# A change to a kernel

A Trainium2 kernel in Tile for eight cores. Each change is traced through the code before it is run; then its result is given, and at the end why.

## The inputs

From the reference program:

~~~python
kernel_name = 'mk_seq_postln_d1_jaxref_r8_65c86a'
~~~

The reference program's inputs, by name, type and shape, before any split over the cores:

~~~text
L0_attn_hidden_states: bfloat16 [2, 512, 512]
L0_attn_in_proj_w: bfloat16 [18560, 512]
L0_attn_conv_w: bfloat16 [10240, 1, 4]
L0_attn_conv_b: bfloat16 [10240]
L0_attn_dt_bias: bfloat16 [128]
L0_attn_D: bfloat16 [128]
L0_attn_norm_w: bfloat16 [8192]
L0_attn_out_proj_w: bfloat16 [512, 8192]
L0_ffn_W_gate: bfloat16 [1376, 512]
L0_ffn_W_up: bfloat16 [1376, 512]
L0_ffn_W_down: bfloat16 [512, 1376]
~~~

## The kernel

This version passes the check below. Lines that stand in the diff are not repeated here, as marked.

~~~python
from contextlib import ExitStack
import concourse.bass as bass
from concourse import mybir
A = mybir.ActivationFunctionType
O = mybir.AluOpType
F32 = mybir.dt.float32
BF = mybir.dt.bfloat16
RG = [list(range(8))]
ALL = ("core_a", "core_b", "hbm")
def input_shard_spec():
    return {
        "L0_attn_dt_bias": (ALL,),
        "L0_attn_D": (ALL,),
        "L0_attn_norm_w": (ALL,),
        "L0_attn_out_proj_w": (None, ALL),
        "L0_ffn_W_gate": (ALL, None),
        "L0_ffn_W_up": (ALL, None),
        "L0_ffn_W_down": (ALL, None),
    }
def kernel(tc, ins, outs):
    nc = tc.nc
    X = ins["L0_attn_hidden_states"]
    W = ins["L0_attn_in_proj_w"]
    out = outs[0]
    pid = nc.sync.partition_id()
# ... lines 26 to 35 stand in the diff
        xn = ld.tile([128, 8, 512], BF, name="xn")
        Xf = X.rearrange("b t d -> (b t) d").rearrange("(c p) d -> p c d", p=128)
        for c in range(4):
            nc.sync.dma_start(out=xn[:, 2 * c : 2 * c + 2, :], in_=Xf[:, 2 * c : 2 * c + 2, :])
        wn = ld.tile([128, 18, 512], BF, name="wn")
        wdt = ld.tile([16, 512], BF, name="wdt")
        def wrows(eng, i0, n, row, p):
            eng.dma_start(
                out=wn[:, i0 : i0 + n, :],
                in_=W[bass.ds(p * (n * 128) + row, n * 128), :].rearrange("(j p) d -> p j d", p=128),
            )
        nc.scalar.dma_start(out=wdt[:], in_=W[bass.ds(apid * 16 + 18432, 16), :])
        wrows(nc.scalar, 8, 1, 16384, apid)
        wrows(nc.scalar, 9, 1, 17408, apid)
        for q in range(4):
            nc.scalar.dma_start(
                out=wn[:, 2 * q : 2 * q + 2, :],
                in_=W[bass.ds(apid * 1024 + (8192 + 256 * q), 256), :].rearrange("(j p) d -> p j d", p=128),
            )
        for q in range(2):
            nc.sync.dma_start(
                out=wn[:, 10 + 4 * q : 14 + 4 * q, :],
                in_=W[bass.ds(pid * 1024 + 512 * q, 512), :].rearrange("(j p) d -> p j d", p=128),
# ... lines 59 to 70 stand in the diff
        nc.sync.dma_start(out=hrow[:, 0:16], in_=ins["L0_attn_dt_bias"][:].unsqueeze(0))
        nc.sync.dma_start(out=hrow[:, 16:32], in_=ins["L0_attn_D"][:].unsqueeze(0))
        nwn = ld.tile([8, 128], BF, name="nwn")
        nc.sync.dma_start(out=nwn[:], in_=ins["L0_attn_norm_w"].rearrange("(j p) -> j p", p=128))
        won = ld.tile([128, 4, 1024], BF, name="won")
        nc.sync.dma_start(out=won[:], in_=ins["L0_attn_out_proj_w"].rearrange("(q p) c -> p q c", p=128))
        wgu = ld.tile([86, 2, 2, 512], BF, name="wgu")
        nc.scalar.dma_start(out=wgu[:, 0], in_=ins["L0_ffn_W_gate"].rearrange("(a p) d -> p a d", p=86))
        nc.scalar.dma_start(out=wgu[:, 1], in_=ins["L0_ffn_W_up"].rearrange("(a p) d -> p a d", p=86))
        wdn = ld.tile([64, 1376], BF, name="wdn")
        nc.scalar.dma_start(out=wdn[:], in_=ins["L0_ffn_W_down"][:, :])
        ones = cp.tile([128, 128], BF, name="ones")
        nc.vector.memset(ones[:], 1.0)
        ident = cp.tile([128, 128], BF, name="ident")
        nc.gpsimd.affine_select(out=ident[:], in_=ones[:], pattern=[[1, 128]], compare_op=O.is_equal, fill=0.0, base=0, channel_multiplier=-1)
        upper = cp.tile([128, 128], BF, name="upper")
        nc.gpsimd.affine_select(out=upper[:], in_=ones[:], pattern=[[1, 128]], compare_op=O.is_ge, fill=0.0, base=0, channel_multiplier=-1)
        strict = cp.tile([128, 128], BF, name="strict")
        nc.gpsimd.affine_select(out=strict[:], in_=ones[:], pattern=[[-1, 128]], compare_op=O.is_gt, fill=0.0, base=0, channel_multiplier=1)
        trirep = cp.tile([128, 128, 16], BF, name="trirep")
        nc.vector.tensor_copy(trirep[:], upper[:].unsqueeze(2).to_broadcast([128, 128, 16]))
        eps = cp.tile([128, 1], F32, name="eps")
        nc.vector.memset(eps[:], 1e-5)
        acol = cp.tile([128, 16], F32, name="acol")
        hi = cp.tile([128, 16], mybir.dt.int32, name="hi")
# ... lines 96 to 102 stand in the diff
        for c in range(0, 8, 2):
            p = ptr()
            for u in range(2):
                for k in range(4):
                    nc.tensor.transpose(p[:, k * 256 + u * 128 : k * 256 + u * 128 + 128], xn[:, c + u, k * 128 : (k + 1) * 128], ident[:])
            nc.vector.tensor_copy(xT[:, :, c * 128 : (c + 2) * 128], p[:].rearrange("p (k t) -> p k t", k=4))
        wT = cp.tile([128, 4, 2320], BF, name="wT")
        p = ptr()
        for k in range(4):
            nc.tensor.transpose(p[:, k * 16 : k * 16 + 16], wdt[:, k * 128 : (k + 1) * 128], ident[0:16, 0:16])
        nc.vector.tensor_copy(wT[:, :, 2304:2320], p[:, 0:64].rearrange("p (k t) -> p k t", k=4))
        def wtr(i, n, eng):
            p = ptr()
            for u in range(n):
                for k in range(4):
                    nc.tensor.transpose(p[:, k * (n * 128) + u * 128 : k * (n * 128) + u * 128 + 128], wn[:, i + u, k * 128 : (k + 1) * 128], ident[:])
            src = p[:, 0 : n * 512].rearrange("p (k t) -> p k t", k=4)
            dst = wT[:, :, i * 128 : (i + n) * 128]
            if eng == 0:
# ... lines 122 to 151 stand in the diff
                nc.tensor.matmul(pd[:, c * 16 : c * 16 + 16], xT[:, k, c * 128 : (c + 1) * 128], wT[:, k, 2304:2320], start=(k == 0), stop=(k == 3))
        z = cp.tile([128, 8, 16], F32, name="z")
        nc.vector.tensor_tensor(out=z[:], in0=pd[:, 0:128].rearrange("p (c h) -> p c h", c=8), in1=hb[:, 0:16].unsqueeze(1).to_broadcast([128, 8, 16]), op=O.add)
        na = cp.tile([128, 8, 16], F32, name="na")
        nc.scalar.activation(na[:], z[:], A.Abs)
        nc.scalar.activation(na[:], na[:], A.Exp, scale=-1.0)
        nc.scalar.activation(na[:], na[:], A.Ln, bias=1.0)
        dt = cp.tile([128, 8, 16], F32, name="dt")
        nc.vector.scalar_tensor_tensor(out=dt[:], in0=z[:], scalar=0.0, in1=na[:], op0=O.max, op1=O.add)
        nc.vector.tensor_scalar(out=dt[:], in0=dt[:], scalar1=0.001, scalar2=100.0, op0=O.max, op1=O.min)
        dA = cp.tile([128, 8, 16], F32, name="dA")
        nc.vector.tensor_tensor(out=dA[:], in0=dt[:], in1=acol[:].unsqueeze(1).to_broadcast([128, 8, 16]), op=O.mult)
        dAb = cp.tile([128, 8, 16], BF, name="dAb")
        nc.vector.tensor_copy(dAb[:], dA[:])
        dAl = cp.tile([128, 8, 16], BF, name="dAl")
        nc.vector.tensor_tensor(out=dAl[:], in0=dA[:], in1=dAb[:], op=O.subtract)
        pe = psa.tile([128, 512], F32, name="pe", tag="a")
        for i, m in enumerate((upper, strict, ones)):
            for q, r in enumerate((dAb, dAl)):
                nc.tensor.matmul(pe[:, i * 128 : i * 128 + 128], m[:], r[:].rearrange("p c h -> p (c h)"), start=(q == 0), stop=(q == 1))
        ex = cp.tile([128, 3, 8, 16], F32, name="ex")
        nc.scalar.activation(ex[:].rearrange("p i c h -> p (i c h)"), pe[:, 0:384], A.Exp)
        exb = cp.tile([128, 3, 8, 16], BF, name="exb")
        nc.vector.tensor_copy(exb[:], ex[:])
        dtb = cp.tile([128, 8, 16], BF, name="dtb")
        nc.vector.tensor_copy(dtb[:], dt[:])
        woT = cp.tile([128, 8, 512], BF, name="woT")
        nw = cp.tile([128, 8], F32, name="nw")
        WgT = cp.tile([128, 8, 1376], BF, name="WgT")
        WdT = cp.tile([128, 8, 11, 64], BF, name="WdT")
        def late_weights():
            pn = ptr()
            nc.tensor.transpose(pn[:, 0:8], nwn[:], ident[0:8, 0:8])
            nc.vector.tensor_copy(nw[:], pn[:, 0:8])
            for j in range(8):
                p = ptr()
# ... lines 188 to 201 stand in the diff
                n = 128 if f < 10 else 96
                nc.tensor.transpose(p[0:n, f * 64 : f * 64 + 64], wdn[:, f * 128 : f * 128 + n], ident[0:64, 0:64])
            nc.vector.tensor_copy(md[:, 0:10, :], p[:, 0:640].rearrange("p (f d) -> p f d", f=10))
            nc.vector.tensor_copy(md[0:96, 10, :], p[0:96, 640:704])
            with tc.collective(replica_groups=RG, shared_outs=[WgT[:], WdT[:]], sems=1) as cc:
                (s,) = cc.sems
                cc.remote_dma_broadcast_einops(
                    WgT[:].rearrange("p g (r f) -> p g r f", r=8), mg[:], remote_sem=s, repeat="R p g f -> S p g R f")
# ... lines 210 to 307 stand in the diff
            lv = wk.tile([128, 1], F32, name="lv")
# ... lines 309 to 410 stand in the diff
~~~

## The check

Each version is built for the chip and then run in the instruction-level simulator with its race detector on. The run must end, and the outputs must be finite and agree with the reference within bounds. A version can fail by a data race, a semaphore race, a deadlock, NaN or inf, wrong values, a read of memory that it has not written, or a refusal by the build. The simulator fills memory that was never written with NaN and refuses most reads of bytes that still belong to an earlier tile. Tile gives a tile its slot at its first write; tiles of one tag take their slots in the order in which the code first writes them, while other ready work may be reordered; a deadlock over slots is found when the kernel is built.

## Change 1, to the kernel above

~~~diff
--- before.py
+++ after.py
@@ -26,10 +26,12 @@
     apid = nc.scalar.partition_id()
     with (
         tc.sbuf_pool(name="const", bufs=1) as cp,
-        tc.sbuf_pool(name="act", bufs=4) as ap_,
+        tc.sbuf_pool(name="xpool", bufs=2) as xpool,
+        tc.sbuf_pool(name="act", bufs=3) as ap_,
         tc.psum_pool(name="psa", bufs=2) as psa,
         tc.psum_pool(name="psb", bufs=3) as psb,
         ExitStack() as stack,
+        tc.manual_schedule(engines={mybir.EngineType.PE, mybir.EngineType.Activation}),
     ):
         ldcm = tc.sbuf_pool(name="ld", bufs=1)
         ld = ldcm.__enter__()
@@ -59,12 +61,12 @@
             )
         CW = ins["L0_attn_conv_w"].rearrange("c o k -> c (o k)")
         CB = ins["L0_attn_conv_b"][:].unsqueeze(0)
-        cw = cp.tile([128, 10, 4], BF, name="cw")
+        cwn = ld.tile([40, 128], BF, name="cwn")
         cbr = cp.tile([1, 1280], BF, name="cbr")
         for (j0, n, row) in ((0, 8, 0), (8, 1, 8192), (9, 1, 9216)):
             nc.sync.dma_start(
-                out=cw[:, j0 : j0 + n, :],
-                in_=CW[bass.ds(pid * (n * 128) + row, n * 128), :].rearrange("(j p) k -> p j k", p=128),
+                out=cwn[j0 * 4 : (j0 + n) * 4, :],
+                in_=CW[bass.ds(pid * (n * 128) + row, n * 128), :].rearrange("(a c) k -> a (c k)", c=32),
             )
             nc.sync.dma_start(out=cbr[:, j0 * 128 : (j0 + n) * 128], in_=CB[:, bass.ds(pid * (n * 128) + row, n * 128)])
         hrow = cp.tile([1, 32], BF, name="hrow")
@@ -96,7 +98,9 @@
         nc.gpsimd.iota(hi[:], pattern=[[1, 16]], base=1, channel_multiplier=0)
         hf = cp.tile([128, 16], F32, name="hf")
         nc.vector.tensor_copy(hf[:], hi[:])
-        prow = cp.tile([1, 1], mybir.dt.int32, name="prow")
+        sel = cp.tile([128, 32], BF, name="sel")
+        nc.gpsimd.affine_select(out=sel[:], in_=ones[:, 0:32], pattern=[[-4, 32]], compare_op=O.is_ge, fill=0.0, base=0, channel_multiplier=1)
+        nc.gpsimd.affine_select(out=sel[:], in_=sel[:], pattern=[[4, 32]], compare_op=O.is_ge, fill=0.0, base=3, channel_multiplier=-1)
         def ptr(name="pt"):
             return psa.tile([128, 1024], BF, name=name, tag="a")
         xT = cp.tile([128, 4, 1024], BF, name="xT")
@@ -122,30 +126,19 @@
                 nc.vector.tensor_copy(dst, src)
             else:
                 nc.scalar.copy(dst, src)
-        for n_, i in enumerate((8, 0, 2, 4, 6, 10, 12, 14, 16)):
-            wtr(i, 2, n_ % 2)
-        dg = cp.tile([128, 10, 4, 128], BF, name="dg")
-        for j in range(10):
-            nc.gpsimd.tensor_tensor(
-                out=dg[:, j],
-                in0=ident[:].unsqueeze(1).to_broadcast([128, 4, 128]),
-                in1=cw[:, j].unsqueeze(2).to_broadcast([128, 4, 128]),
-                op=O.mult,
-            )
         ph = psa.tile([128, 512], F32, name="ph", tag="a")
         nc.tensor.matmul(ph[:, 0:32], ones[0:1, :], hrow[:], start=True, stop=True)
         hb = cp.tile([128, 32], F32, name="hb")
         nc.vector.tensor_copy(hb[:], ph[:, 0:32])
         Dbc = cp.tile([128, 16], BF, name="Dbc")
         nc.vector.tensor_copy(Dbc[:], ph[:, 16:32])
-        pidt = cp.tile([128, 1], F32, name="pidt")
-        pidi = cp.tile([128, 8], F32, name="pidi")
         vp = nc.vector.partition_id()
         iot = cp.tile([128, 8, 16], mybir.dt.int32, name="iot")
         nc.gpsimd.iota(iot[:], pattern=[[16, 8], [1, 16]], base=1, channel_multiplier=0)
         iof = cp.tile([128, 8, 16], F32, name="iof")
         nc.vector.tensor_copy(iof[:], iot[:])
         nc.vector.tensor_scalar(out=acol[:], in0=iof[:, bass.ds(vp, 1), :].rearrange("p a h -> p (a h)"), scalar1=-1.0, scalar2=None, op0=O.mult)
+        nc.scalar.preload_act_table_set("natural_log_exp_and_others")
         pd = psa.tile([128, 512], F32, name="pd", tag="a")
         for c in range(8):
             for k in range(4):
@@ -188,14 +181,14 @@
                 for q in range(4):
                     nc.tensor.transpose(p[:, q * 128 : (q + 1) * 128], won[:, q, j * 128 : (j + 1) * 128], ident[:])
                 nc.vector.tensor_scalar(out=woT[:, j, :], in0=p[:, 0:512], scalar1=nw[:, j : j + 1], scalar2=None, op0=O.mult)
-            mg = cp.tile([128, 8, 172], BF, name="mg")
+            mg = ld.tile([128, 8, 172], BF, name="mg")
             for g in range(2):
                 p = ptr()
                 for k in range(4):
                     for a in range(2):
                         nc.tensor.transpose(p[:, k * 172 + a * 86 : k * 172 + a * 86 + 86], wgu[:, g, a, k * 128 : (k + 1) * 128], ident[0:86, 0:86])
                 nc.vector.tensor_copy(mg[:, g * 4 : g * 4 + 4, :], p[:, 0:688].rearrange("p (k f) -> p k f", k=4))
-            md = cp.tile([128, 11, 64], BF, name="md")
+            md = ld.tile([128, 11, 64], BF, name="md")
             nc.vector.memset(md[:, 10, :], 0.0)
             p = ptr()
             for f in range(11):
@@ -210,98 +203,129 @@
                 cc.remote_dma_broadcast_einops(
                     WdT[:].rearrange("p r f d -> p r (f d)"), md[:].rearrange("p f d -> p (f d)"), remote_sem=s, repeat="R p f -> S p R f")
                 cc.wait_inc(s, 32, acquire=[WgT[:], WdT[:]])
-        xp = [cp.tile([128, 10, 515], BF, name="xp")] * 2
-        nc.gpsimd.memset(xp[0][:, :, 0:3], 0.0)
-        def inproj(b):
-            for n_, j in enumerate((8, 9, 0, 1, 2, 3, 4, 5, 6, 7)):
-                p = psa.tile([128, 512], F32, name="pi", tag="a")
-                for k in range(4):
-                    nc.tensor.matmul(p[:], wT[:, k, j * 128 : (j + 1) * 128], xT[:, k, b * 512 : (b + 1) * 512], start=(k == 0), stop=(k == 3))
-                nc.scalar.copy(xp[b][:, j, 3:515], p[:])
-        def front(b, c):
-            g = b * 4 + c
-            pg = psb.tile([128, 1024], F32, name="pg", tag="b")
+        pcw = ptr()
+        nc.tensor.transpose(pcw[:, 0:40], cwn[:], ident[0:40, 0:40])
+        cwT = cp.tile([128, 40], BF, name="cwT")
+        nc.vector.tensor_copy(cwT[:], pcw[:, 0:40])
+        Wd = cp.tile([128, 40, 32], BF, name="Wd")
+        nc.vector.tensor_tensor(out=Wd[:], in0=sel[:].unsqueeze(1).to_broadcast([128, 40, 32]), in1=cwT[:].unsqueeze(2).to_broadcast([128, 40, 32]), op=O.mult)
+        xps, xsh = {}, {}
+        def inproj(p, half):
+            if half == 0:
+                xps[p] = xpool.tile([128, 10, 259], BF, name="xp")
+                if p % 2 == 0:
+                    nc.gpsimd.memset(xps[p][:, :, 0:3], 0.0)
+                else:
+                    nc.gpsimd.tensor_copy(xps[p][:, :, 0:3], xps[p - 1][:, :, 256:259])
+            for j in ((8, 0, 2), (4, 6))[half]:
+                t = psa.tile([128, 512], F32, name="pi", tag="a")
+                for u in range(2):
+                    for k in range(4):
+                        nc.tensor.matmul(t[:, u * 256 : (u + 1) * 256], wT[:, k, (j + u) * 128 : (j + u + 1) * 128], xT[:, k, p * 256 : (p + 1) * 256], start=(k == 0), stop=(k == 3))
+                nc.vector.tensor_copy(xps[p][:, j : j + 2, 3:259], t[:].rearrange("p (u t) -> p u t", u=2))
+            if half == 1:
+                xsh[p] = xpool.tile([128, 10, 4, 256], BF, name="xsh")
+                for q in range(4):
+                    for k in range(4):
+                        nc.sync.dma_start(out=xsh[p][k:128:4, :, q, :], in_=xps[p][32 * q : 32 * q + 32, :, k : k + 256])
+        sgs, xss, bcs, bcTs, Ms, xdts, xDs, xdds, cbms, Rs = {}, {}, {}, {}, {}, {}, {}, {}, {}, {}
+        pgs, pxs, pbs, pys, psts, pyds, ygs, drs, ygTs = {}, {}, {}, {}, {}, {}, {}, {}, {}
+        prevs = {}
+        v3 = lambda t: t.rearrange("p (h d) -> p h d", h=16)
+        bcast = lambda t: t.unsqueeze(2).to_broadcast([128, 16, 64])
+        ok = lambda g: 0 <= g < 8
+        def gate(g):
+            pg = pgs[g] = psb.tile([128, 1024], F32, name="pg", tag="b")
             for n in range(2):
                 for k in range(4):
                     nc.tensor.matmul(pg[:, n * 512 : (n + 1) * 512], xT[:, k, g * 128 : (g + 1) * 128], wT[:, k, 1280 + n * 512 : 1280 + (n + 1) * 512], start=(k == 0), stop=(k == 3))
-            sg = ap_.tile([128, 1024], BF, name="sg")
-            nc.scalar.activation(sg[:], pg[:], A.Silu)
-            px = psb.tile([128, 1024], F32, name="px", tag="b")
+        def conv(g):
+            t0 = (g % 2) * 128
+            xv = xsh[g // 2]
+            px = pxs[g] = psb.tile([128, 1024], F32, name="px", tag="b")
+            pb = pbs[g] = psa.tile([128, 512], F32, name="pb", tag="a")
+            nc.tensor.matmul(pb[:, 0:256], ones[0:1, :], cbr[:, 1024:1280], start=True, stop=False)
             for n in range(2):
                 nc.tensor.matmul(px[:, n * 512 : (n + 1) * 512], ones[0:1, :], cbr[:, n * 512 : (n + 1) * 512], start=True, stop=False)
-            for j in range(8):
-                for k in range(4):
-                    nc.tensor.matmul(px[:, j * 128 : (j + 1) * 128], xp[b][:, j, c * 128 + k : c * 128 + k + 128], dg[:, j, k, :], start=False, stop=(j % 4 == 3 and k == 3))
-            xs = ap_.tile([128, 1024], BF, name="xs")
-            nc.scalar.activation(xs[:], px[:], A.Silu)
-            pb = psa.tile([128, 512], F32, name="pb", tag="a")
-            nc.tensor.matmul(pb[:, 0:256], ones[0:1, :], cbr[:, 1024:1280], start=True, stop=False)
-            for j in (8, 9):
-                for k in range(4):
-                    nc.tensor.matmul(pb[:, (j - 8) * 128 : (j - 7) * 128], xp[b][:, j, c * 128 + k : c * 128 + k + 128], dg[:, j, k, :], start=False, stop=(j == 9 and k == 3))
-            bc = ap_.tile([128, 256], BF, name="bc")
-            nc.scalar.activation(bc[:], pb[:, 0:256], A.Silu)
-            return sg, xs, bc
-        prev = [None]
-        def ssd(b, c, sg, xs, bc, snd):
-            g = b * 4 + c
-            v3 = lambda t: t.rearrange("p (h d) -> p h d", h=16)
-            bcast = lambda t: t.unsqueeze(2).to_broadcast([128, 16, 64])
-            pt = ptr()
-            for i in range(2):
-                nc.tensor.transpose(pt[:, i * 128 : (i + 1) * 128], bc[:, i * 128 : (i + 1) * 128], ident[:])
-            bcT = wk.tile([128, 256], BF, name="bcT")
-            nc.vector.tensor_copy(bcT[:], pt[:, 0:256])
-            pc = psa.tile([128, 512], F32, name="pc", tag="a")
-            nc.tensor.matmul(pc[:, 0:128], bcT[:, 0:128], bcT[:, 128:256], start=True, stop=True)
-            cbm = wk.tile([128, 128], BF, name="cbm")
-            nc.vector.tensor_tensor(out=cbm[:], in0=pc[:, 0:128], in1=upper[:], op=O.mult)
-            R = wk1.tile([128, 128, 16], BF, name="R")
-            nc.vector.tensor_tensor(out=R[:], in0=trirep[:], in1=dAb[:, g, :].unsqueeze(1).to_broadcast([128, 128, 16]), op=O.mult)
-            E = wk1.tile([128, 16, 128], BF, name="E")
+            for j in (8, 9, 0, 1, 2, 3, 4, 5, 6, 7):
+                for q in range(4):
+                    o_ = (px[:, j * 128 + q * 32 : j * 128 + q * 32 + 32] if j < 8 else pb[:, (j - 8) * 128 + q * 32 : (j - 8) * 128 + q * 32 + 32])
+                    nc.tensor.matmul(o_, xv[:, j, q, t0 : t0 + 128], Wd[:, j * 4 + q, :], start=False, stop=(q == 3 and j in (9, 3, 7)))
+        def silus(g):
+            sgs[g] = ap_.tile([128, 1024], BF, name="sg")
+            nc.scalar.activation(sgs[g][:], pgs.pop(g)[:], A.Silu)
+            bcs[g] = ap_.tile([128, 256], BF, name="bc")
+            nc.scalar.activation(bcs[g][:], pbs.pop(g)[:, 0:256], A.Silu)
+            xss[g] = ap_.tile([128, 1024], BF, name="xs", bufs=2)
+            nc.scalar.activation(xss[g][:], pxs.pop(g)[:], A.Silu)
+        def make_R(g):
+            Rs[g] = wk1.tile([128, 128, 16], BF, name="R")
+            nc.vector.tensor_tensor(out=Rs[g][:], in0=trirep[:], in1=dAb[:, g, :].unsqueeze(1).to_broadcast([128, 128, 16]), op=O.mult)
+        Es = {}
+        def seg(g):
+            Es[g] = wk1.tile([128, 16, 128], BF, name="E")
+            R = Rs.pop(g)
+            nc.scalar.preload_act_table_set("natural_log_exp_and_others")
             for i in range(2):
                 ps = psb.tile([128, 1024], F32, name="ps", tag="b")
                 for q in range(2):
                     l0 = i * 64 + q * 32
                     nc.tensor.matmul(ps[:, q * 512 : (q + 1) * 512], strict[:], R[:, l0 : l0 + 32, :].rearrange("p l h -> p (l h)"), start=True, stop=True)
-                nc.scalar.activation(E[:, :, i * 64 : (i + 1) * 64], ps[:].rearrange("p (l h) -> p h l", h=16), A.Exp)
-            M = wk.tile([128, 16, 128], BF, name="M")
-            nc.vector.tensor_tensor(out=M[:], in0=E[:], in1=cbm[:].unsqueeze(1).to_broadcast([128, 16, 128]), op=O.mult)
-            xdt = wk.tile([128, 1024], BF, name="xdt")
-            nc.gpsimd.tensor_tensor(out=v3(xdt[:]), in0=v3(xs[:]), in1=bcast(dtb[:, g, :]), op=O.mult)
-            xD = wk.tile([128, 1024], BF, name="xD")
-            nc.gpsimd.tensor_tensor(out=v3(xD[:]), in0=v3(xs[:]), in1=bcast(Dbc[:]), op=O.mult)
+                nc.scalar.activation(Es[g][:, :, i * 64 : (i + 1) * 64], ps[:].rearrange("p (l h) -> p h l", h=16), A.Exp)
+        def bctr(g):
+            pt = ptr()
+            for i in range(2):
+                nc.tensor.transpose(pt[:, i * 128 : (i + 1) * 128], bcs[g][:, i * 128 : (i + 1) * 128], ident[:])
+            bcTs[g] = wk.tile([128, 256], BF, name="bcT")
+            nc.vector.tensor_copy(bcTs[g][:], pt[:, 0:256])
+        def cbt(g):
+            pc = psa.tile([128, 512], F32, name="pc", tag="a")
+            nc.tensor.matmul(pc[:, 0:128], bcTs[g][:, 0:128], bcTs[g][:, 128:256], start=True, stop=True)
+            cbms[g] = wk.tile([128, 128], BF, name="cbm")
+            nc.vector.tensor_tensor(out=cbms[g][:], in0=pc[:, 0:128], in1=upper[:], op=O.mult)
+        def make_M(g):
+            Ms[g] = wk.tile([128, 16, 128], BF, name="M")
+            nc.vector.tensor_tensor(out=Ms[g][:], in0=Es.pop(g)[:], in1=cbms[g][:].unsqueeze(1).to_broadcast([128, 16, 128]), op=O.mult)
+        def pool_products(g):
+            xs = xss[g]
+            xdts[g] = wk.tile([128, 1024], BF, name="xdt")
+            nc.gpsimd.tensor_tensor(out=v3(xdts[g][:]), in0=v3(xs[:]), in1=bcast(dtb[:, g, :]), op=O.mult)
+            if g % 4 < 3:
+                xdds[g] = wk1.tile([128, 1024], BF, name="xdd")
+                nc.gpsimd.tensor_tensor(out=v3(xdds[g][:]), in0=v3(xdts[g][:]), in1=bcast(exb[:, 1, g, :]), op=O.mult)
+            xDs[g] = wk1.tile([128, 1024], BF, name="xD")
+            nc.gpsimd.tensor_tensor(out=v3(xDs[g][:]), in0=v3(xs[:]), in1=bcast(Dbc[:]), op=O.mult)
+        def y_pe(g):
+            c = g % 4
             if c > 0:
-                py = psb.tile([128, 1024], F32, name="py", tag="b")
+                py = pys[g] = psb.tile([128, 1024], F32, name="py", tag="b")
                 for n in range(2):
-                    nc.tensor.matmul(py[:, n * 512 : (n + 1) * 512], bcT[:, 128:256], prev[0][:, n * 512 : (n + 1) * 512], start=True, stop=True)
+                    nc.tensor.matmul(py[:, n * 512 : (n + 1) * 512], bcTs[g][:, 128:256], prevs[g][:, n * 512 : (n + 1) * 512], start=True, stop=True)
+            if c < 3:
+                pst = psts[g] = psb.tile([128, 1024], F32, name="pst", tag="b")
+                for n in range(2):
+                    nc.tensor.matmul(pst[:, n * 512 : (n + 1) * 512], bcs[g][:, 0:128], xdds[g][:, n * 512 : (n + 1) * 512], start=True, stop=True)
+            pyd = pyds[g] = psb.tile([128, 1024], F32, name="pyd", tag="b")
+            for h in range(16):
+                nc.tensor.matmul(pyd[:, h * 64 : (h + 1) * 64], Ms[g][:, h, :], xdts[g][:, h * 64 : (h + 1) * 64], start=True, stop=True)
+        def y_vec(g):
+            c = g % 4
+            if c > 0:
                 t1 = wk1.tile([128, 1024], BF, name="t1")
-                nc.vector.tensor_tensor(out=v3(t1[:]), in0=v3(py[:]), in1=bcast(ex[:, 0, g, :]), op=O.mult)
-                t2 = xD
-                nc.vector.tensor_tensor(out=t2[:], in0=t1[:], in1=xD[:], op=O.add)
-            else:
-                t2 = xD
+                nc.vector.tensor_tensor(out=v3(t1[:]), in0=v3(pys.pop(g)[:]), in1=bcast(ex[:, 0, g, :]), op=O.mult)
+                nc.vector.tensor_tensor(out=xDs[g][:], in0=t1[:], in1=xDs[g][:], op=O.add)
             if c < 3:
-                xdd = wk1.tile([128, 1024], BF, name="xdd")
-                nc.gpsimd.tensor_tensor(out=v3(xdd[:]), in0=v3(xdt[:]), in1=bcast(exb[:, 1, g, :]), op=O.mult)
-                pst = psb.tile([128, 1024], F32, name="pst", tag="b")
-                for n in range(2):
-                    nc.tensor.matmul(pst[:, n * 512 : (n + 1) * 512], bc[:, 0:128], xdd[:, n * 512 : (n + 1) * 512], start=True, stop=True)
-                nprev = wk.tile([128, 1024], BF, name="nprev")
+                prevs[g + 1] = wk.tile([128, 1024], BF, name="nprev")
+                pst = psts.pop(g)
                 if c == 0:
-                    nc.scalar.copy(nprev[:], pst[:])
+                    nc.vector.tensor_copy(prevs[g + 1][:], pst[:])
                 else:
                     pv = wk1.tile([128, 1024], BF, name="pv")
-                    nc.gpsimd.tensor_tensor(out=v3(pv[:]), in0=v3(prev[0][:]), in1=bcast(exb[:, 2, g, :]), op=O.mult)
-                    nc.vector.tensor_tensor(out=nprev[:], in0=pst[:], in1=pv[:], op=O.add)
-                prev[0] = nprev
-            pyd = psb.tile([128, 1024], F32, name="pyd", tag="b")
-            for h in range(16):
-                nc.tensor.matmul(pyd[:, h * 64 : (h + 1) * 64], M[:, h, :], xdt[:, h * 64 : (h + 1) * 64], start=True, stop=True)
-            y = wk.tile([128, 1024], BF, name="y")
-            nc.vector.tensor_tensor(out=y[:], in0=pyd[:], in1=t2[:], op=O.add)
-            yg = y
-            nc.vector.tensor_tensor(out=yg[:], in0=y[:], in1=sg[:], op=O.mult)
+                    nc.gpsimd.tensor_tensor(out=v3(pv[:]), in0=v3(prevs[g][:]), in1=bcast(exb[:, 2, g, :]), op=O.mult)
+                    nc.vector.tensor_tensor(out=prevs[g + 1][:], in0=pst[:], in1=pv[:], op=O.add)
+            yg = ygs[g] = wk1.tile([128, 1024], BF, name="y")
+            nc.vector.tensor_tensor(out=yg[:], in0=pyds.pop(g)[:], in1=xDs[g][:], op=O.add)
+            nc.vector.tensor_tensor(out=yg[:], in0=yg[:], in1=sgs[g][:], op=O.mult)
             sq = wk1.tile([128, 1024], BF, name="sq")
             ss = wk.tile([128, 1], F32, name="ss")
             nc.scalar.activation(sq[:], yg[:], A.Square, accum_out=ss[:])
@@ -309,102 +333,158 @@
             nc.scalar.activation(lv[:], ss[:], A.Ln, scale=1.0 / 1024, bias=eps[:])
             rs = wk.tile([128, 1], F32, name="rs")
             nc.scalar.activation(rs[:], lv[:], A.Exp, scale=-0.5)
-            dr = wk.tile([128, 128], BF, name="dr")
-            nc.vector.tensor_scalar(out=dr[:], in0=ident[:], scalar1=rs[:], scalar2=None, op0=O.mult)
+            drs[g] = wk.tile([128, 128], BF, name="dr")
+            nc.vector.tensor_scalar(out=drs[g][:], in0=ident[:], scalar1=rs[:], scalar2=None, op0=O.mult)
+        def yt(g):
             pyt = psb.tile([128, 1024], F32, name="pyt", tag="b")
             for j in range(8):
-                nc.tensor.matmul(pyt[:, j * 128 : (j + 1) * 128], yg[:, j * 128 : (j + 1) * 128], dr[:], start=True, stop=True)
-            ygT = wk1.tile([128, 1024], BF, name="ygT")
-            nc.scalar.copy(ygT[:], pyt[:])
+                nc.tensor.matmul(pyt[:, j * 128 : (j + 1) * 128], ygs[g][:, j * 128 : (j + 1) * 128], drs[g][:], start=True, stop=True)
+            ygTs[g] = wk1.tile([128, 1024], BF, name="ygT")
+            nc.scalar.copy(ygTs[g][:], pyt[:])
+        snds = {}
+        def outproj(g):
+            b, c = divmod(g, 4)
+            if c == 0:
+                snds[b] = wk1.tile([128, 8, 4, 64], BF, name="snd")
             po = psa.tile([128, 512], F32, name="po", tag="a")
             for q in range(4):
                 for j in range(8):
-                    nc.tensor.matmul(po[:, q * 128 : (q + 1) * 128], woT[:, j, q * 128 : (q + 1) * 128], ygT[:, j * 128 : (j + 1) * 128], start=(j == 0), stop=(j == 7))
-            for q in range(4):
+                    nc.tensor.matmul(po[:, q * 128 : (q + 1) * 128], woT[:, j, q * 128 : (q + 1) * 128], ygTs[g][:, j * 128 : (j + 1) * 128], start=(j == 0), stop=(j == 7))
+            for r in range(2):
                 nc.vector.scalar_tensor_tensor(
-                    out=snd[:, :, c, q, :], in0=xT[:, q, g * 128 : (g + 1) * 128].rearrange("p (r i) -> p r i", r=8), scalar=0.125,
-                    in1=po[:, q * 128 : (q + 1) * 128].rearrange("p (r i) -> p r i", r=8), op0=O.mult, op1=O.add)
-        fin = [cp.tile([64, 8, 512], BF, name="fin")] * 2
-        def tail(b, snd):
-            rcv = wk1.tile([128, 8, 256], BF, name="rcv")
+                    out=snds[b][:, 2 * c + r], in0=xT[:, :, g * 128 + r * 64 : g * 128 + (r + 1) * 64], scalar=0.125,
+                    in1=po[:].rearrange("p (q t) -> p q t", q=4)[:, :, r * 64 : (r + 1) * 64], op0=O.mult, op1=O.add)
+        T = {}
+        def tail_a2a(b):
+            rcv = T["rcv", b] = wk1.tile([128, 8, 256], BF, name="rcv")
             with tc.collective(replica_groups=RG, shared_outs=[rcv[:]], sems=1) as cc:
                 (s,) = cc.sems
-                cc.remote_dma_broadcast_einops(rcv[:], snd[:].rearrange("p r c q i -> p r (c q i)"), remote_sem=s, rearrange="R p S f -> S p R f")
+                cc.remote_dma_broadcast_einops(rcv[:], snds[b][:].rearrange("p r q i -> p r (q i)"), remote_sem=s, rearrange="R p S f -> S p R f")
                 cc.wait_inc(s, 16, acquire=[rcv[:]])
-            a4 = wk1.tile([128, 4, 256], F32, name="a4")
-            nc.vector.tensor_tensor(out=a4[:], in0=rcv[:, 0:4, :], in1=rcv[:, 4:8, :], op=O.add)
-            a2 = a4
-            nc.vector.tensor_tensor(out=a2[:, 0:2, :], in0=a4[:, 0:2, :], in1=a4[:, 2:4, :], op=O.add)
-            r1 = wk1.tile([128, 4, 64], BF, name="r1")
-            nc.vector.tensor_tensor(
-                out=r1[:].rearrange("p q (c i) -> p c q i", c=4), in0=a2[:, 0, :].rearrange("p (c q i) -> p c q i", c=4, q=4),
-                in1=a2[:, 1, :].rearrange("p (c q i) -> p c q i", c=4, q=4), op=O.add)
-            r2 = wk1.tile([128, 4, 64], BF, name="r2")
-            nc.vector.tensor_tensor(out=r2[:], in0=r1[:], in1=r1[:], op=O.mult)
+        def tail_ln(b):
+            rcv = T["rcv", b]
+            pr = psa.tile([128, 512], F32, name="pr", tag="a")
+            for r in range(8):
+                nc.tensor.matmul(pr[:, 0:256], ident[:], rcv[:, r, :], start=(r == 0), stop=(r == 7))
+            r12 = wk1.tile([128, 2, 4, 64], BF, name="r12")
+            prv = pr[:, 0:256].rearrange("p (q t) -> p q t", q=4)
+            nc.vector.tensor_copy(r12[:, 0], prv)
+            nc.vector.tensor_tensor(out=r12[:, 1], in0=r12[:, 0], in1=r12[:, 0], op=O.mult)
             pl = psa.tile([128, 512], F32, name="pl", tag="a")
-            for i, r in enumerate((r1, r2)):
-                for q in range(4):
-                    nc.tensor.matmul(pl[:, i * 64 : (i + 1) * 64], ones[:], r[:, q, :], start=(q == 0), stop=(q == 3))
-            mu = wk.tile([128, 64], F32, name="mu")
+            for q in range(4):
+                nc.tensor.matmul(pl[:, 0:128], ones[:], r12[:, :, q, :], start=(q == 0), stop=(q == 3))
+            mu = wk1.tile([128, 64], F32, name="mu")
             nc.vector.tensor_scalar(out=mu[:], in0=pl[:, 0:64], scalar1=1.0 / 512, scalar2=None, op0=O.mult)
-            m2 = wk.tile([128, 64], F32, name="m2")
+            m2 = wk1.tile([128, 64], F32, name="m2")
             nc.vector.tensor_tensor(out=m2[:], in0=mu[:], in1=mu[:], op=O.mult)
-            vr = wk.tile([128, 64], F32, name="vr")
+            vr = wk1.tile([128, 64], F32, name="vr")
             nc.vector.scalar_tensor_tensor(out=vr[:], in0=pl[:, 64:128], scalar=1.0 / 512, in1=m2[:], op0=O.mult, op1=O.subtract)
             nc.vector.tensor_scalar(out=vr[:], in0=vr[:], scalar1=0.0, scalar2=None, op0=O.max)
             nc.scalar.activation(vr[:], vr[:], A.Ln, bias=eps[:])
             nc.scalar.activation(vr[:], vr[:], A.Exp, scale=-0.5)
             xc = wk1.tile([128, 4, 64], F32, name="xc")
-            nc.vector.tensor_tensor(out=xc[:], in0=r1[:], in1=mu[:].unsqueeze(1).to_broadcast([128, 4, 64]), op=O.subtract)
-            x1 = wk1.tile([128, 4, 64], BF, name="x1")
+            nc.vector.tensor_tensor(out=xc[:], in0=r12[:, 0], in1=mu[:].unsqueeze(1).to_broadcast([128, 4, 64]), op=O.subtract)
+            x1 = T["x1", b] = wk1.tile([128, 4, 64], BF, name="x1")
             nc.vector.tensor_tensor(out=x1[:], in0=xc[:], in1=vr[:].unsqueeze(1).to_broadcast([128, 4, 64]), op=O.mult)
-            pgu = [psb.tile([128, 1024], F32, name=f"pgu{i}", tag="b") for i in range(2)]
-            for f in range(11):
-                n = 128 if f < 10 else 96
-                for gu in range(2):
+        def tail_up(b):
+            x1 = T["x1", b]
+            pgu = T["pgu", b] = [psb.tile([128, 1024], F32, name=f"pgu{i}", tag="b") for i in range(2)]
+            for gu in range(2):
+                for f in range(11):
+                    n = 128 if f < 10 else 96
                     o_ = pgu[gu][0:n, f * 64 : (f + 1) * 64]
                     for k in range(4):
                         nc.tensor.matmul(o_, WgT[:, gu * 4 + k, f * 128 : f * 128 + n], x1[:, k, :], start=(k == 0), stop=(k == 3))
+        def tail_act(b):
+            pgu = T["pgu", b]
             sl = wk1.tile([128, 704], BF, name="sl")
-            hT = wk1.tile([128, 704], BF, name="hT")
+            hT = T["hT", b] = wk1.tile([128, 704], BF, name="hT")
             for (n, lo, hi_) in ((128, 0, 640), (96, 640, 704)):
                 nc.scalar.activation(sl[0:n, lo:hi_], pgu[0][0:n, lo:hi_], A.Silu)
                 nc.vector.tensor_tensor(out=hT[0:n, lo:hi_], in0=pgu[1][0:n, lo:hi_], in1=sl[0:n, lo:hi_], op=O.mult)
-            pf = psa.tile([128, 512], F32, name="pf", tag="a")
+        def tail_down(b):
+            x1, hT = T["x1", b], T["hT", b]
+            pf = T["pf", b] = psa.tile([128, 512], F32, name="pf", tag="a")
             for q in range(4):
                 nc.tensor.matmul(pf[0:64, q * 128 : (q + 1) * 128], x1[:, q, :], ident[:], start=(q == 0), stop=False)
             for f in range(11):
                 n = 128 if f < 10 else 96
                 nc.tensor.matmul(pf[0:64, :], hT[0:n, f * 64 : (f + 1) * 64], WdT[0:n, :, f, :], start=False, stop=(f == 10))
-            st = wk.tile([64, 6], F32, name="st")
-            nc.vector.bn_stats(out=st[:], in_=pf[0:64, :])
-            mv = wk.tile([64, 2], F32, name="mv")
+            y2 = T["y2", b] = wk1.tile([64, 512], F32, name="y2")
+            nc.vector.tensor_copy(y2[:], pf[0:64, :])
+            st = wk1.tile([64, 6], F32, name="st")
+            nc.vector.bn_stats(out=st[:], in_=y2[:])
+            mv = T["mv", b] = wk1.tile([64, 2], F32, name="mv")
             nc.vector.bn_aggr(out=mv[:], in_=st[:])
-            rv = wk.tile([64, 1], F32, name="rv")
+        fin = cp.tile([64, 8, 512], BF, name="fin")
+        def tail_out(b):
+            mv, y2 = T["mv", b], T["y2", b]
+            rv = wk1.tile([64, 1], F32, name="rv")
             nc.scalar.activation(rv[:], mv[:, 1:2], A.Ln, bias=eps[0:64, :])
             nc.scalar.activation(rv[:], rv[:], A.Exp, scale=-0.5)
             ot = wk1.tile([64, 512], BF, name="ot")
-            nc.vector.tensor_scalar(out=ot[:], in0=pf[0:64, :], scalar1=mv[:, 0:1], scalar2=rv[:], op0=O.subtract, op1=O.mult)
-            with tc.collective(replica_groups=RG, shared_outs=[fin[b][:]], sems=1) as cc:
+            nc.vector.tensor_scalar(out=ot[:], in0=y2[:], scalar1=mv[:, 0:1], scalar2=rv[:], op0=O.subtract, op1=O.mult)
+            with tc.collective(replica_groups=RG, shared_outs=[fin[:]], sems=1) as cc:
                 (s,) = cc.sems
-                cc.remote_dma_broadcast_einops(fin[b][:], ot[:], remote_sem=s, repeat="R p f -> S p R f")
-                cc.wait_inc(s, 16, acquire=[fin[b][:]])
-            for c in range(4):
-                nc.sync.dma_start(
-                    out=out[b, c * 128 : (c + 1) * 128, :].rearrange("(r i) d -> i r d", r=8),
-                    in_=fin[b][c * 16 : (c + 1) * 16])
-        snd = [cp.tile([128, 8, 4, 4, 16], BF, name=f"snd{b}") for b in range(2)]
-        inproj(0)
-        fr = [front(0, c) for c in range(4)]
+                cc.remote_dma_broadcast_einops(fin[:], ot[:], remote_sem=s, repeat="R p f -> S p R f")
+                cc.wait_inc(s, 16, acquire=[fin[:]])
+            nc.sync.dma_start(out=out[b].rearrange("(r i) d -> i r d", r=8), in_=fin[:])
+        wtr(8, 2, 0)
+        wtr(0, 2, 1)
+        wtr(2, 2, 0)
+        inproj(0, 0)
+        wtr(4, 2, 1)
+        wtr(6, 2, 0)
+        inproj(0, 1)
+        for n_, i in enumerate((10, 12, 14, 16)):
+            wtr(i, 2, n_ % 2)
+        inproj(1, 0)
+        inproj(1, 1)
         late_weights()
         ldcm.__exit__(None, None, None)
         wk = stack.enter_context(tc.sbuf_pool(name="wk", bufs=2, reuse_waits="tile"))
         wk1 = stack.enter_context(tc.sbuf_pool(name="wk1", bufs=1, reuse_waits="tile"))
-        for c in range(4):
-            ssd(0, c, *fr[c], snd[0])
-        inproj(1)
-        fr = [front(1, c) for c in range(4)]
-        tail(0, snd[0])
-        for c in range(4):
-            ssd(1, c, *fr[c], snd[1])
-        tail(1, snd[1])
+        make_R(0)
+        for g in range(-2, 8):
+            if ok(g + 1):
+                seg(g + 1)
+                bctr(g + 1)
+                cbt(g + 1)
+                pool_products(g + 1)
+            if ok(g):
+                y_pe(g)
+                y_vec(g)
+            if g == 5:
+                tail_ln(0)
+            if g == 7:
+                tail_out(0)
+            if ok(g + 1):
+                make_M(g + 1)
+            if ok(g + 2):
+                gate(g + 2)
+                conv(g + 2)
+            if ok(g):
+                yt(g)
+            if g == 6:
+                tail_act(0)
+            if ok(g + 2):
+                silus(g + 2)
+                if g + 2 > 0:
+                    make_R(g + 2)
+            if -1 <= g <= 2:
+                inproj((g + 5) // 2, (g + 5) % 2)
+            if ok(g):
+                outproj(g)
+            if g == 3:
+                tail_a2a(0)
+            if g == 5:
+                tail_up(0)
+            if g == 6:
+                tail_down(0)
+        tail_a2a(1)
+        tail_ln(1)
+        tail_up(1)
+        tail_act(1)
+        tail_down(1)
+        nc.scalar.preload_act_table_set("natural_log_exp_and_others")
+        tail_out(1)
~~~

### Trace

1. Hunks in order.
 - Pools: new `xpool` (bufs 2), `act` 4 to 3, and PE and Activation placed under `manual_schedule`.
 - Conv weights: `cw` becomes `cwn` [40,128] in `ld`.
 - `prow` becomes `sel` [128,32].
 - `dg`, `pidt`, `pidi` go; a table preload is added.
 - `mg`, `md` move from `cp` to `ld`.
 - Inproj, conv and the scan are split into stages. `xp` and `xsh` are tiles of 256 tokens, PSUM keeps tags "a" (2) and "b" (3), and many work tiles move from `wk` to `wk1`.
 - The tail is split, `snd` is re-indexed to [128,8,4,64], and the loop runs g = -2..7.

2. Conv arithmetic. `cwn` row a = 4j+q holds (c k), so after the transpose `cwT[4c+k, 4j+q]` is tap k of channel 128j+32q+c. `sel` keeps 4m <= p <= 4m+3, so Wd carries that tap in column m = c. `xsh[p][k:128:4, :, q, :]` receives `xps[p][32q:32q+32, :, k:k+256]`, so partition 4c+k holds token t+k-3. The sum over partitions is the four-tap conv. Row counts (32, 4, 4) match `j0*4:(j0+n)*4`. The values are right.

3. Halo. `xp` columns 256..258 are tokens 253..255, copied to columns 0..2 for p = 1 and 3; p = 0 and 2 start a batch and get zeros. Loop calls: g=-1 inproj(2,0), g=0 (2,1), g=1 (3,0), g=2 (3,1). conv(4) at g=2 reads `xsh[2]` written at g=0, and conv(6) at g=4 reads `xsh[3]` written at g=2. Every read has its writer under that key.

4. Accumulate bits. In `conv`, each of the two banks of `px`, and `pb`, gets one `start=True` bias matmul, then only `start=False`. The Trainium skill's PSUM page says a first matmul clears the whole bank's bits; no second one falls inside these groups. In `inproj` the u=1 start follows the finished u=0 group, whose data stays.

5. PSUM space. psa 2 banks plus psb 3 x 2 banks = 8 banks, the whole memory.

6. Can tag "b" deadlock? A middle trip, g=2: ps, ps are drained by Exp; py, pst, pyd by `y_vec`; pg and px are held until `silus(4)`, and pyt takes the third slot, drained by the `ygT` copy ahead of those silus on Activation. At g=5 pgu0 and pgu1 are taken after `silus(7)` and held until `tail_act(0)` at g=6. Meanwhile ps, ps, py, pst, pyd, pyt pass one at a time through the one free slot, each drained by work that precedes `tail_act`. Slots come from a free pool, so this proceeds.

7. Tag "a": pb is the only tile held across stages, until `silus`, and no other "a" tile is written by PE between. The pr and pl tiles at g=5 are drained before pb needs them gone.

8. Single-slot work tiles. `xdd` and `xD` of g+1 precede `y_vec(g)` in the code while slot g is still in use. `xD(g+1)` needs yg(g) finished; code order puts `pv(g)` on GpSimd after it. Would strict order lock? GpSimd and Vector are not in the manual set, so `pv(g)` may go ahead while `xD(g+1)` lacks a slot. E(g+1) follows M(g), and R(g+2) follows seg(g+1). These close.

9. Tail. `snds[b][:, 2c+r]` takes tokens 128c+64r, that is rank 2c+r, and `out[b].rearrange("(r i) d -> i r d", r=8)` agrees. The residual at 0.125 summed over eight cores is whole. `r12[:, :, q, :]` gives 128 columns, sums then squares. `pr` shapes agree.

10. Does SBUF still hold everything? Growth is large: `xsh` alone is 10·4·256·2 = 20480 bytes, twice. Bytes per partition, small tiles rounded to 32.
 - `cp`: cbr 2560, hrow 64, four masks 1024, trirep 4096, eps 32, acol/hi/hf 192, sel 64, xT 8192, wT 18560, hb 128, Dbc 32, iot/iof 1024, z/na/dt/dA 2048, dAb/dAl 512, ex 1536, exb 768, dtb 256, woT 8192, nw 32, WgT 22016, WdT 11264, cwT 96, Wd 2560, fin 8192. Sum 93440.
 - `xpool`: 2·(5184+20480) = 51328. Running 144768.
 - `act`: sg 6144, bc 1536, xs 4096 = 11776. Running 156544.

11. First phase, with `ld`: xn 8192, wn 18432, wdt 1024, nwn 256, cwn 256, won 8192, wgu 4096, wdn 2752, mg 2752, md 1408 = 47360. Total 203904. The Trainium skill's SBUF page gives 224 KiB less 16 KiB of descriptor scratch, about 208 KiB = 212992. This phase fits.

12. Second phase, `ld` closed, `wk` and `wk1` open over cp, xpool and act.
 - `wk`: bcT 512, cbm 256, M 4096, xdt 2048, nprev 2048, ss/lv/rs 96, dr 256 = 9312, twice 18624.
 - `wk1`: R 4096, E 4096, seven of 2048 (xdd, xD, t1, pv, y, sq, ygT) 14336, snd 4096, rcv 4096, r12 1024, mu/m2/vr 768, xc 1024, x1 512, sl/hT 2816, y2 2048, st/mv/rv 96, ot 1024 = 40032.
 - Total 156544 + 18624 + 40032 = 215200, over 212992 by 2208.

13. Is that excess a rounding artefact? Rounding adds only a few hundred bytes here (eps, cwT, xp and the small columns), so the raw sum stays over by more than 1.5 KB. Could a pool be closed by then? `xpool` and `act` are in the outer `with`, and only `ldcm.__exit__` is called. Could tags share? Each named tile has its own name and no `tag=` in SBUF. The passing version sums the same way to about 203.7 KB, under the limit, so the count does not contradict it.

14. Weighing. The dataflow, PSUM slots and indices trace through cleanly; the riskiest spot, `xD` against `pv`, closes on reordering. Space is met first, at build, on every schedule: the second phase needs about 2 KB more per partition than the stated usable size. The doubt is whether exactly 16 KiB is reserved in this build, since the margin is about 1%. The forecast is a refusal by the build for lack of SBUF space.

Verdict before the run: the build refuses it (chance of passing: 35 in 100).

### Result

The version was refused by the build.

~~~text
ValueError: Not enough space for pool "wk1" with 39.09375 kb per partition, max_allocated=0 in MemoryType.SB. There was 36.78125 kb per partition left
Pool allocated at kernel.py:502
~~~

## Trying a fix

Step 12 found it: its `wk1` sum, 40032 bytes, is the message's 39.09375 kb; 36.78125 kb, 37664 bytes, remained. A repair must free 2368 bytes. One slot fewer in `act` frees 2048 (`sg`) plus 512 (`bc`); `y_pe(g)` and `y_vec(g)` finish with both before `silus(g + 2)`.

~~~diff
--- before.py
+++ after.py
@@ -28,5 +28,5 @@
         tc.sbuf_pool(name="const", bufs=1) as cp,
         tc.sbuf_pool(name="xpool", bufs=2) as xpool,
-        tc.sbuf_pool(name="act", bufs=3) as ap_,
+        tc.sbuf_pool(name="act", bufs=2) as ap_,
         tc.psum_pool(name="psa", bufs=2) as psa,
         tc.psum_pool(name="psb", bufs=3) as psb,
~~~

The patch frees 2560 bytes, leaving 40224 for the 40032 of `wk1`, so 192 bytes remain spare. At `silus(g + 2)` only the tiles of g + 1 are live, and `xs` already has two slots, so no circular slot wait should arise. The risk is a fault the refusal hid: the manual order against the held PSUM slots, or `mg` and `md` sent from `ld`, which then closes. Passing is more likely than not. Chance of passing: 72 in 100.

The patched version passed the check.

The run bears out the space count: the build accepts the pools, and the check finds nothing behind the refusal, though the patched version was not run on a chip. The patch cures the fault. It gives up the third slot of `sg` and `bc`. It adds no wait on Activation for `sg`, since `Square` in `y_vec(g)` already follows the product that reads it. The 192 spare bytes are arithmetic; the run prints no total.

## Why change 1 failed

The build gives each pool one size in bytes per partition, and it must fit beside the pools open with it; the message shows this rule. The limit of 224 KiB less 16 KiB of scratch is the Trainium skill's. Before the change there was no `xsh` or `xpool`, one shared `xp` of 10304 bytes, and a `wk1` of about 33024 bytes by the printed lines, with `y` and `xD` in `wk`.

On a chip. The build refuses this version, so no program exists and nothing reaches a chip.

The trace in hindsight. The forecast was right, and step 12 decided it. Its excess of 2208 bytes is too small. The message gives 40032 − 37664 = 2368, so 160 bytes are in use or reserved beyond what the trace listed; the printed lines do not show where. Step 14's doubt about the usable size is settled to within those bytes. Steps 6 to 8 found no slot deadlock, and the patched version, which keeps those stages with one slot fewer for `sg` and `bc`, passed. The trace named no second fault, and none showed.

To carry over. When a change adds or enlarges a tile or a pool, or moves tiles between pools, sum every pool open at each pool's opening in bytes, including those entered late after another closes. Setup tiles left in the constant pool, single-use tiles under separate names and slots beyond the number of live tiles all count in full.
